# A change to a kernel

A Trainium2 kernel in raw Bass. Each change is traced through the code before it is run; then its result is given, and at the end why.

## The inputs

From the reference program:

~~~python
kernel_name = 'mk_xattn_seq_d4_seqx_r4_88f8f2'
~~~

The reference program's inputs, by name, type and shape:

~~~text
x: float32 [32, 128, 1024]
ctx_4096: float32 [32, 128, 1024]
mask_Bx1x4096_ff1: float32 [32, 1, 1024]
L0_xattn_W_in: float32 [384, 128]
L0_xattn_b_in: float32 [384]
L0_xattn_W_out: float32 [128, 128]
L0_xattn_b_out: float32 [128]
L1_xattn_Wq: float32 [1024, 1024]
L1_xattn_Aq: float32 [1024, 16]
L1_xattn_Bq: float32 [16, 1024]
L1_xattn_Wk: float32 [1024, 256]
L1_xattn_Ak: float32 [1024, 16]
L1_xattn_Bk: float32 [16, 256]
L1_xattn_Wv: float32 [1024, 256]
L1_xattn_Av: float32 [1024, 16]
L1_xattn_Bv: float32 [16, 256]
L1_xattn_Wo: float32 [1024, 1024]
L1_xattn_Ao: float32 [1024, 16]
L1_xattn_Bo: float32 [16, 1024]
L2_xattn_W_in: float32 [384, 128]
L2_xattn_b_in: float32 [384]
L2_xattn_W_out: float32 [128, 128]
L2_xattn_b_out: float32 [128]
L3_xattn_W1: float32 [6, 6]
L3_xattn_g1: float32 [6]
L3_xattn_b1: float32 [6]
L3_xattn_W2: float32 [3, 6]
L3_xattn_g2: float32 [3]
L3_xattn_b2: float32 [3]
L3_xattn_W3: float32 [1, 3]
L3_xattn_g3: float32 [1]
L3_xattn_b3: float32 [1]
~~~

## The kernel

This version passes the check below. Parts that the changes do not touch are left out, as marked.

~~~python
import numpy as np
import concourse.bass as bass
from concourse import mybir
from contextlib import ExitStack
B, C, T = 32, 128, 1024
H0, CHUNK = 8, 64
D0 = C // H0
NH, NKV = 32, 8
HD = T // NH
R = 16
LORA = 32.0 / 16.0
KNN = 30
# ... lines 13 to 15 left out
P = 128
NT = T // P
KC = T // P
ROUNDS = 4
PAIRS = NT * KNN
PIECES, PW = 5, PAIRS // 5
# ... lines 22 to 28 left out
def program(nc, x_in, ctx_in, mask_in, w_in, b_qkv, w_out, wq, wk, wv, wo, at, bq, bk, bv, bo,
            mlp_k, consts, out, NB=B):
    f32, u32, bf16 = mybir.dt.float32, mybir.dt.uint32, mybir.dt.bfloat16
    ALU, ACT, AX = mybir.AluOpType, mybir.ActivationFunctionType, mybir.AxisListType
    TOTAL = NB * PAIRS
# ... lines 34 to 42 stand in the diff
    NCH = COLS // CW
    PCH = PCOLS // CW
    stack = ExitStack()
    with stack:
        def sb(name, shape, dt=f32):
            return stack.enter_context(nc.sbuf_tensor(name, shape, dt))
        def sem(name):
            return stack.enter_context(nc.semaphore(name))
        table_dram = nc.dram_tensor("x3T_scratch", [NB, T, C], f32).ap()
# ... lines 52 to 58 stand in the diff
        Wq = arena[:, o:o + KC * T].rearrange("p (k n) -> p k n", k=KC); o += KC * T
        Wo = arena[:, o:o + KC * T].rearrange("p (k n) -> p k n", k=KC); o += KC * T
        Wk = arena[:, o:o + KC * 256].rearrange("p (k n) -> p k n", k=KC); o += KC * 256
        Wv = arena[:, o:o + KC * 256].rearrange("p (k n) -> p k n", k=KC); o += KC * 256
        tab_flat = arena[:, o:o + NT * C]
        o += NT * C
        xxrow = arena[:, o:o + T]; o += T
        SPARE = o
        o = 3 * B * PAIRS
        ctx = arena[:, o:o + T]
        X0 = arena[:, o + T:o + 2 * T]
        X1 = sb("X1", [P, T])
# ... lines 71 to 73 left out
        reg = sb("reg", [P, 3 * T + V1W + V2W])
        q_sb, kT = reg[:, 0:T], reg[:, T:2 * T]
        hT_flat = reg[:, 2 * T:3 * T]
        hT = hT_flat.rearrange("p (k n) -> p k n", k=KC)
        tab = hT_flat.rearrange("p (t r) -> p t r", t=NT)
        q1 = kT
        V1 = reg[:, 3 * T:3 * T + V1W].rearrange("p (h d) -> p h d", d=HD + 1)
        V2 = reg[:, 3 * T + V1W:3 * T + V1W + V2W].rearrange("p (c e d) -> p c e d", e=2, d=VW)
        kexp = sb("kexp", [P, 2048])
        OT = sb("OT", [P, T])
        ctxT = sb("ctxT", [P, NT, P])
        S01 = sb("S01", [P, 2 * T])
        S = [S01[:, n * T:(n + 1) * T] for n in range(2)]
        ET = sb("ET", [P, T])
# ... lines 88 to 91 left out
        roots_of = two(arena[:, SPARE:SPARE + 2 * PAIRS])
        sq_zy, factor = two(tab_flat[:, 0:2 * PAIRS]), two(tab_flat[:, 2 * PAIRS:4 * PAIRS])
        hyp, offset = sq_zy[:, 0, :], sq_zy[:, 1, :]
        pd01 = sb("pd01", [P, 2 * T])
        pd = [pd01[:, n * T:(n + 1) * T] for n in range(2)]
        gat = sb("gat", [P, 4 * T])
        OHW = OHROWS * 2 * P
        oh = [gat[:, :].bitcast(bf16)[:, n * OHW:(n + 1) * OHW] for n in range(NOH)]
        k1_plain = gat[:, 4 * T - 256:4 * T]
# ... lines 101 to 107 left out
        maskT = sb("maskT", [P, T])
# ... lines 109 to 123 left out
        WL = [sb(f"WL{n}", [P, 4 * P]) for n in range(2)]
        bL = sb("bL", [P, 2, 4])
        bqs = sb("bqs", [P, 2])
        bof = sb("bof", [P, 2])
        con = sb("con", [P, consts.shape[1]])
        ident = con[:, 0:128]
        parity = con[:, 128:130]
        ones96 = con[:, 130:226]
        iota_p = con[:, 226:227]
        blockmask = con[:, 227:231]
        headmask = con[:, 231:235]
        pairmask = con[:, 235:237]
        negone = con[:, 237:238]
        eps = con[:, 238:239]
        neg_part = con[96:102, 239:240]
        iota64 = con[:, 243:307]
# ... lines 140 to 148 left out
        LROWS = [slice(64 * r, 64 * r + R) for r in range(2)]
        loraA = [reg[rows, 0:3072] for rows in LROWS]
        loraO = [kexp[rows, 0:1024] for rows in LROWS]
        loraB = [gat[rows, 0:2560] for rows in LROWS]
        def pb(name, n):
            return stack.enter_context(nc.psum_tensor(name, [P, 512 * n], f32))
        SC = [pb("SCA", 2), pb("SCB", 2)]
        TP = pb("TP", 2)
        PD = pb("PD", 1)
        MISC = pb("MISC", 1)
        w_ld, lora_ps, lora_done, bo_ps, prep_done = (sem(n) for n in (
            "w_ld", "lora_ps", "lora_done", "bo_ps", "prep_done"))
        lora_ld = sem("lora_ld")
        w1_ld = [sem(f"w1_ld{n}") for n in range(4)]
        ctx_ld, x_ld, mask_ld, x3_st, table_st, sph_st = (sem(n) for n in (
            "ctx_ld", "x_ld", "mask_ld", "x3_st", "table_st", "sph_st"))
# ... lines 165 to 174 left out
        kexp_done, exp_done, et_evac, ot_evac, std_done, tab_done, sqrt_done, atan_done = (sem(n) for n in (
            "kexp_done", "exp_done", "et_evac", "ot_evac", "std_done", "tab_done", "sqrt_done", "atan_done"))
# ... lines 177 to 186 left out
        bias_ready, side_ready = sem("bias_ready"), sem("side_ready")
# ... lines 188 to 191 left out
        part_ld = [sem(f"part_ld{q}") for q in range(PARTS)]
        mlp_ld, stat_in, stat_ps, tstd_done, coef_done, h3_st, att_ld, att_lin, att_in, att_exp = (sem(n) for n in (
            "mlp_ld", "stat_in", "stat_ps", "tstd_done", "coef_done", "h3_st", "att_ld", "att_lin", "att_in", "att_exp"))
        l1_ready, l1_seen, h1_lin, h1_done, l2_ready, h2_done, a2_lin, a2_done, l3_ready, l3_seen, h3_done = (
            sem(n) for n in ("l1_ready", "l1_seen", "h1_lin", "h1_done", "l2_ready", "h2_done", "a2_lin", "a2_done",
# ... lines 197 to 203 left out
        chan = lambda rows, n, width: arena[0:rows, bass.ds(n * width, width)]
        hstat = reg[:, 0:2 * 6 * NCH].rearrange("p (j n) -> p j n", j=2)
        MK = kexp[:, 0:mlp_k.shape[1]]
        o = 0
        k1 = MK[0:GR, o:o + 5 * 2 * GR].rearrange("p (a n) -> p a n", a=5); o += 5 * 2 * GR
        k2 = MK[0:GR, o:o + 2 * GR].rearrange("p (h n) -> p h n", h=2); o += 2 * GR
        k3 = MK[0:GR, o:o + G]; o += G
        group_mean = MK[0:GR, o:o + GR]; o += GR
        all_mean = MK[0:G, o:o + P]; o += P
        g1, b1, g2, b2, g3, b3 = (MK[:, o + a:o + b] for a, b in ((0, 2), (2, 4), (4, 5), (5, 6), (6, 7), (7, 8)))
        L1w = ET[0:GR, 0:2 * GR]
        act2 = [S[0], S[1], pd[0]]
# ... lines 216 to 224 stand in the diff
        BD = [free[0:GROWS, n * UC * 64:(n + 1) * UC * 64].rearrange("r (h p j l) -> r h p j l", h=2, p=32, l=LV)
              for n in range(2)]
        WT = [w.rearrange("p (l c j) -> p l c j", l=LV, j=4) for w in (free[:, 8192:12288], reg[:, 0:4096])]
        X3D = [w.rearrange("p (l c) -> p l c", l=LV) for w in (free[:, 12288:14336], kexp[:, :])]
# ... lines 229 to 231 left out
        x3b = [ctx, X0]
# ... lines 233 to 237 left out
        attT = [TP[0:GROWS, n * 512:n * 512 + 256] for n in range(2)]
        FIN = [PD, MISC]
        hmv = small[:, 0:4].rearrange("p (j s) -> p j s", j=2)
        stat, mean, tstd, dev = (small[:, o:o + 2] for o in (4, 6, 8, 10))
# ... lines 242 to 252 left out
        def settle(eng):
            eng.sem_inc(waited, 1)
        WCHUNKS = [(W, kc, w) for W, w in ((Wk, NKV * HD), (Wv, NKV * HD), (Wq, T), (Wo, T)) for kc in range(KC)]
        A_OF = [{id(Wq): a[:, 0:1024], id(Wk): a[:, 1024:2048], id(Wv): a[:, 2048:3072], id(Wo): o}
                for a, o in zip(loraA, loraO)]
        B_OF = [{id(Wq): b[:, 0:1024], id(Wk): b[:, 1024:1280], id(Wv): b[:, 1280:1536], id(Wo): b[:, 1536:2560]}
                for b in loraB]
# ... lines 260 to 265 stand in the diff
                sp.dma_start(loraO[r], at[3, :, :]).then_inc(lora_ld, 16)
                for (lo, hi), d in (((0, 1024), bq), ((1024, 1280), bk), ((1280, 1536), bv), ((1536, 2560), bo)):
# ... lines 268 to 282 stand in the diff
                sp.dma_start(lo_dram, loT[:, :]).then_inc(lo_st, 16)
                sp.dma_start(idx_dram[b, :, :], idT[:, :]).then_inc(id_st, 16)
                sp.wait_ge(lo_st, i * 16 + 16)
                sp.wait_ge(id_st, i * 16 + 16)
# ... lines 287 to 302 left out
            with sp.Fori(0, NB // 2) as pair:
# ... lines 304 to 311 left out
            for q in range(1, PARTS - 1):
# ... lines 313 to 318 left out
            load_part(sp, PARTS - 1)
            for q in range(PARTS):
                sp.wait_ge(l3_seen, (q + 1) * PCH // 2)
                sp.dma_start(h3_dram[q, :, :, :, :].rearrange("f g p w -> (f g) (p w)"),
                             arena[0:G, q * PCOLS:(q + 1) * PCOLS]).then_inc(h3_st, 16)
                sp.wait_ge(h3_st, 16 * (q + 1))
                for f in range(PIECES):
                    sp.dma_start(att_part(q).rearrange("p (b f w) -> p b f w", f=PIECES, w=PW)[:, :, f, :],
# ... lines 327 to 344 left out
            with sp.Fori(0, NB // 2 - 1) as pair:
# ... lines 346 to 356 left out
        def _(pool):
# ... lines 358 to 426 left out
            def tangents(i, part=None):
# ... lines 428 to 433 left out
                if part in (None, 0):
# ... lines 435 to 439 left out
                    G_.tensor_tensor(flag, sph[:, 1, :], sph[:, 2, :], ALU.mult).then_inc(div_in, 1)
# ... lines 441 to 450 left out
            def turn(i):
                pool.wait_ge(atan_done, i + 1)
                settle(pool)
                G_.tensor_tensor(sph[:, 1:3, :], sph[:, 1:3, :], factor, ALU.mult).then_inc(turn_step, 1)
# ... lines 455 to 457 left out
                G_.tensor_tensor(sph[:, 2, :], sph[:, 2, :], offset, ALU.add).then_inc(sph_done, 1)
                pool.wait_ge(sph_done, i + 2)
                settle(pool)
            def consume(i, n):
# ... lines 462 to 476 left out
                G_.tensor_tensor(crd[:, n * OHROWS:(n + 1) * OHROWS, :, :].rearrange("p k a c -> p (k a) c"),
                                 prod[:, :, 0, :], prod[:, :, 1, :], ALU.add).then_inc(crd_done, 1)
# ... lines 479 to 482 left out
            def rounds(i):
# ... lines 484 to 511 left out
                def blend(s, y):
# ... lines 513 to 517 left out
                    G_.tensor_tensor(y[:, :], y[:, :], maskT[:, :], ALU.mult).then_inc(blend_step, 1)
                    pool.wait_ge(blend_step, i * 2 + s + 1)
                    settle(pool)
                    G_.tensor_tensor(X1[:, :], X1[:, :], X0[:, :], ALU.add).then_inc((sum_done, res_done)[s], 1)
# ... lines 522 to 554 left out
            with pool.Fori(0, NB // 2) as pair:
# ... lines 556 to 566 left out
            def split(i, par, k):
# ... lines 568 to 576 left out
                step(G_.tensor_scalar(Lf[par], idl[par], 1.0 / HV, -(0.5 - 0.5 / HV), ALU.mult, ALU.add))
                step(G_.tensor_scalar(Lf[par], Lf[par], ROUNDER, None, ALU.add))
                step(G_.tensor_scalar(Lf[par], Lf[par], -ROUNDER, None, ALU.add))
                step(G_.tensor_scalar(Ltmp, Lf[par], -float(HV), None, ALU.mult))
                G_.tensor_tensor(Hf[par], Ltmp, idl[par], ALU.add).then_inc(lh_done, 1)
            with pool.Fori(0, NB // 2) as pair:
                for odd in range(2):
                    split(pair * 2 + odd, odd, pair)
# ... lines 585 to 605 stand in the diff
                    pe.wait_ge(*behind)
                if part < 2:
                    last = mm(PD[0:96, :], ones96, X0[:, part * 512:(part + 1) * 512], start=True, stop=True)
                else:
                    for t in range(NT):
                        last = mm(PD[:, t:t + 1], X0[:, t * P:(t + 1) * P], negone, start=True, stop=True)
                last.then_inc(xx_ready, 1)
            def distance(b, t, h, behind=None):
                if behind:
                    pe.wait_ge(*behind)
                if t == 0 and h == 0:
                    pe.wait_ge(xx_evac, b * 3 + 3)
                    pe.wait_ge(xx_parts, b + 1)
                    pe.wait_ge(ctx_ld, b * 16 + 16)
                mm(PD[:, :], ctx[:, t * P:(t + 1) * P], ctx[:, h * 512:(h + 1) * 512], start=True, stop=False)
# ... lines 621 to 626 stand in the diff
                pe.wait_ge(gather_ready, i + 1)
                pe.wait_ge(nb_used, i * GROUPS + 1)
                for n, w in enumerate((lof, idxf)):
                    flat = w[:, :, :].rearrange("p t k -> p (t k)")
                    for half in range(2):
                        last = nc.tensor.transpose(MISC[0:GROWS, n * 256 + half * P:n * 256 + (half + 1) * P],
                                                   flat[:, half * GROWS:(half + 1) * GROWS], ident)
                last.then_inc(split_ready, 1)
            def fill(i, n, place, ahead=0):
                pe.wait_ge(oh_done, i * GROUPS + n + 1)
                pe.wait_ge(nb_used, i * GROUPS + n + 1 - ahead)
                for kk in range(OHROWS):
                    for half in range(2):
                        o = (2 * kk + half) * 3 * NT
                        for part in range(3):
                            last = mm(place[:, o:o + 3 * NT], oh[n % NOH][:, kk * 256 + half * P:kk * 256 + (half + 1) * P],
# ... lines 643 to 654 left out
            def rounds(i):
                def keys(s):
# ... lines 657 to 660 left out
                    for h in range(2):
                        last = mm(SC[1][:, h * 512:(h + 1) * 512], WL[s][:, 128:256], ctx[:, h * 512:(h + 1) * 512],
                                  start=True, stop=True)
                    last.then_inc(k_ready, 1)
                def queries(s):
# ... lines 666 to 669 left out
                    for h in range(2):
                        last = mm(SC[0][:, h * 512:(h + 1) * 512], WL[s][:, 0:128], ctx[:, h * 512:(h + 1) * 512],
                                  start=True, stop=True)
                    last.then_inc(q_ready, 1)
                def chunk_values(s):
                    pe.wait_ge(*((proj_evac, i * 2 + 1) if s else (oproj_used, i + 1)))
                    own = WL[s][:, 256:384].rearrange("p (q e d) -> p q e d", e=2, d=D0)
                    for n in range(T // CHUNK):
                        for h in range(2):
                            last = mm(TP[64 * h:64 * h + 64, n * 64:(n + 1) * 64],
                                      ctx[:, n * CHUNK:(n + 1) * CHUNK], own[:, :, h, :], start=True, stop=True)
                    last.then_inc(v_ready, 1)
                def turn_context():
                    pe.wait_ge(v2_evac, i * 2 + 1)
                    for t in range(NT):
                        last = nc.tensor.transpose(TP[:, t * P:(t + 1) * P], ctx[:, t * P:(t + 1) * P], ident)
                    last.then_inc(ctxT_ready, 1)
                def turn_hidden():
                    pe.wait_ge(v2_evac, i * 2 + 2)
                    pe.wait_ge(xl_done, i * 2 + 2)
                    for kc in range(KC):
                        last = nc.tensor.transpose(TP[:, kc * P:(kc + 1) * P], X1[:, kc * P:(kc + 1) * P], ident)
                    last.then_inc(hT_ready, 1)
                def full_keys():
                    pe.wait_ge(ctxT_evac, i + 1)
                    pe.wait_ge(et_evac, i * 24 + 12)
                    for c in range(2):
                        for kc in range(KC):
                            last = mm(SC[1][:, c * P:(c + 1) * P], Wk[:, kc, c * P:(c + 1) * P], ctxT[:, kc, :],
                                      start=(kc == 0), stop=(kc == KC - 1))
                    last.then_inc(k_ready, 1)
                def full_values():
                    pe.wait_ge(ctxT_evac, i + 1)
                    pe.wait_ge(et_evac, i * 24 + 12)
                    for kc in range(KC):
                        last = mm(SC[1][:, 512:768], ctxT[:, kc, :], Wv[:, kc, :], start=(kc == 0), stop=(kc == KC - 1))
# ... lines 706 to 714 left out
                def scores(s, g):
                    pe.wait_ge(et_evac, i * 24 + 8 * s + 2 * g + 2)
                    if s == 2:
# ... lines 718 to 720 left out
                        for b in range(2):
                            c = 2 * g + b
                            for half in range(2):
                                rows, o = slice(64 * half, 64 * half + 64), half * 512 + b * 256
# ... lines 725 to 740 left out
                    wide = kexp[:, (g % 2) * T:(g % 2 + 1) * T].rearrange("p (h t) -> p h t", h=4)
                    for j in range(4):
                        for half in range(2):
                            k = j ^ half
                            c, o, rows = 4 * g + k, half * 512 + (j // 2) * 256, slice(64 * half, 64 * half + 64)
# ... lines 746 to 932 left out
            with pe.Fori(0, NB // 2) as pair:
# ... lines 934 to 937 left out
            x3_half(NB, 1, (tab_done, NB * 2 + 1))
            split(NB)
            pe.wait_ge(split_evac, NB + 1)
# ... lines 941 to 953 stand in the diff
                pe.wait_ge(l1_seen, n + 1)
                first_layer(n, n % 2)
            for n in range(PCH - AHEAD, GROUPS):
                fill(NB, n, (MISC, PD)[n % 2], 1)
            def second_layer(n, u):
# ... lines 959 to 968 stand in the diff
                    pe.wait_ge(stat_in, 2 * l + n + 1)
                    if l < 2:
                        w = 2 - l
                        mm(PD[0:GR, 0:w], group_mean, stat[0:GR, 0:w], start=True, stop=True).then_inc(stat_ps, 1)
                    else:
# ... lines 974 to 991 stand in the diff
                for u in range(PCH // 2):
                    n = i * (PCH // 2) + u
                    pe.wait_ge(a2_done, n + 1)
                    pe.wait_ge(h3_done, n + 1)
                    for h in range(2):
                        last = mm(SC[u % 2][0:G, h * CW:(h + 1) * CW], k3, act2[u % 3][0:GR, h * CW:(h + 1) * CW],
# ... lines 998 to 1007 left out
            def chunk(i, c):
# ... lines 1009 to 1014 left out
                for p in range(16):
                    for h in range(2):
                        last = mm(SC[c % 2][64 * h:64 * h + 64, p * 64:(p + 1) * 64], A1[c % 2][:, h, p, :],
# ... lines 1018 to 1020 left out
            def final(i, par, k, half, piece):
# ... lines 1022 to 1027 left out
                for l in range(4 * piece, 4 * piece + 4):
                    for h in range(2):
                        last = mm(FIN[h][:, half * 256:(half + 1) * 256], X3D[par][64 * h:64 * h + 64, l, :],
# ... lines 1031 to 1065 left out
            with pe.Fori(0, (NB - 4) // 4) as four:
                for u in range(4):
                    aggregate(four * 4 + 2 + u, u % 2, four * 2 + 1 + u // 2)
            aggregate(NB - 2, 0, NB // 2 - 1)
            aggregate(NB - 1, 1, NB // 2 - 1, last=True)
# ... lines 1071 to 1080 stand in the diff
                    act.wait_ge(atan_in, b)
                if part < 2:
                    A(xxrow[0:96, part * 512:(part + 1) * 512], PD[0:96, :], ACT.Copy, scale=-0.5).then_inc(xx_evac, 1)
                else:
# ... lines 1085 to 1096 left out
            act.wait_ge(ctx_ld, 16)
            A(X0[:, :], ctx[:, :], ACT.Square).then_inc(sq_done, 1)
# ... lines 1099 to 1106 left out
            def rounds(i):
                def key_evacuate(s):
# ... lines 1109 to 1111 left out
                    A(kT, SC[1][:, :], ACT.Identity, bias=bL[:, s, 1:2]).then_inc(k_evac, 1)
                    act.wait_ge(k_evac, i * 3 + 2 * s + 1)
                def query_evacuate(s):
# ... lines 1115 to 1117 left out
                    A(q_sb, SC[0][:, :], ACT.Identity, bias=bqs[:, s:s + 1], scale=0.25).then_inc(q_evac, 1)
                def value_evacuate(s):
                    act.wait_ge(v_ready, i * 2 + s + 1)
                    for h in range(2):
                        rows = slice(64 * h, 64 * h + 64)
                        last = A(V2[rows, :, h, 0:D0], TP[rows, :].rearrange("p (c d) -> p c d", d=D0), ACT.Copy)
                    last.then_inc(v2_evac, 1)
                def expand(s, g):
                    act.wait_ge(scores_ready, i * 24 + 1 + max(0, 8 * s + 2 * g - 2))
                    for h in range(4):
                        o = (g % 2) * T + h * 256
                        last = A(kexp[:, o:o + 256], kT[:, g * 256:(g + 1) * 256], ACT.Copy, scale=headmask[:, h:h + 1])
                    last.then_inc(kexp_done, 1)
                def context_evacuate():
# ... lines 1132 to 1134 left out
                    A(ctxT[:, :, :].rearrange("p t c -> p (t c)"), TP[:, :], ACT.Copy).then_inc(ctxT_evac, 1)
                def hidden_evacuate():
                    act.wait_ge(table_st, i * 16 + 16)
                    act.wait_ge(hT_ready, i + 1)
                    A(hT_flat, TP[:, :], ACT.Copy).then_inc(hT_evac, 1)
                def full_key_evacuate():
                    act.wait_ge(k_ready, i * 3 + 2)
                    A(k1_plain, SC[1][:, 0:256], ACT.Copy).then_inc(k_evac, 1)
                    act.wait_ge(k_evac, i * 3 + 2)
                def full_value_evacuate():
                    act.wait_ge(v1_ready, i + 1)
                    A(V1[:, :, 0:HD], SC[1][:, 512:768].rearrange("p (h d) -> p h d", d=HD), ACT.Copy).then_inc(v1_evac, 1)
# ... lines 1147 to 1164 left out
                def evict(s, h):
# ... lines 1166 to 1168 left out
                    A(ET[:, o:o + 512], SC[h // 2 % 2][:, o:o + 512], ACT.Copy).then_inc(et_evac, 1)
# ... lines 1170 to 1188 left out
                def project_evacuate(s, y):
                    act.wait_ge(oproj_ready, i * 3 + s + 1)
                    A(y[:, :], TP[:, :], ACT.Identity, bias=bof[:, s:s + 1]).then_inc(proj_evac, 1)
# ... lines 1192 to 1202 left out
                def load_ahead():
                    act.wait_ge(pair_ready, i * 4 + 4)
                    act.dma_start(hT_flat, ctx_in[(i + 1) % NB, :, :]).then_inc(ahead_ld, 16)
                def load_context():
                    act.wait_ge(pd_evac, i * 16 + 16)
                    act.wait_ge(v_ready, i * 2 + 2)
                    act.dma_start(ctx[:, :], ctx_in[(i + 1) % NB, :, :]).then_inc(ctx_ld, 16)
# ... lines 1210 to 1353 left out
            act.sem_inc(h1_lin, 2)
            act.sem_inc(h3_done, 2)
            def norm_root(l, rows):
                act.wait_ge(stat_ps, 2 * l + 2)
                w = 2 if l == 0 else 1
                A(tstd[0:rows, 0:w], PD[0:rows, 0:w], ACT.Sqrt, bias=eps[0:rows, :]).then_inc(tstd_done, 1)
                act.wait_ge(coef_done, l + 2)
            norm_root(0, GR)
            with act.Fori(0, NCH // 2) as i:
                for u in range(2):
                    n = i * 2 + u
                    act.wait_ge(l1_ready, n + NCH + 1)
                    act.wait_ge(l2_ready, n + 1)
                    for h in range(2):
                        last = A(S[u][0:GR, h * CW:(h + 1) * CW], SC[u][0:GR, h * CW:(h + 1) * CW], ACT.Identity,
                                 scale=gain[0:GR, h:h + 1], bias=shift[0:GR, h:h + 1])
                    last.then_inc(h1_lin, 1)
            norm_root(1, GR)
            def second_norm(n, u):
                act.wait_ge(l3_ready, n + 1)
                settle(act)
                A(act2[u % 3][0:GR, :], chan(GR, n, 2 * CW), ACT.Identity,
                  scale=gain[0:GR, 2:3], bias=shift[0:GR, 2:3]).then_inc(a2_lin, 1)
            def logits(n, u):
                act.wait_ge(l3_ready, n + 4)
                settle(act)
                A(chan(G, n, 2 * CW), SC[u % 2][0:G, :], ACT.Copy).then_inc(h3_done, 1)
            def third_part(first, last):
                for u in range(PCH // 2):
                    if not last or u + 2 < PCH // 2:
# ... lines 1384 to 1387 left out
            if PARTS > 1:
                with act.Fori(0, PARTS - 1) as i:
                    third_part(i * (PCH // 2), False)
            third_part((PARTS - 1) * (PCH // 2), True)
            norm_root(2, P)
            act.wait_ge(att_ld, 16 * PIECES * PARTS)
            for q in range(PARTS):
# ... lines 1395 to 1398 left out
            for q in range(PARTS):
                exponentials(q)
            def blocks(i, v, part):
                half, w = v // 2, v % 2
                if part == 0:
                    act.wait_ge(ba_done, i * 2 + half + 5)
                    act.wait_ge(chunk_ready, i * 8 + 2 * v + 2)
                src = BA[half].rearrange("r (h p) l -> r h p l", h=2)[:, :, 32 * w:32 * w + 32, :]
                for j in (2 * part, 2 * part + 1):
                    last = A(BD[v % 2][:, :, :, j, :], src, ACT.Copy, scale=blockmask[0:GROWS, j:j + 1])
                if part:
                    last.then_inc(bd_done, 1)
            def columns(i, c):
# ... lines 1412 to 1415 left out
                A(WT[half][:, :, c % 4 * 16:c % 4 * 16 + 16, :].rearrange("p l c j -> p l (c j)"),
                  SC[c % 2][:, :].rearrange("p (n l) -> p l n", l=LV), ACT.Copy).then_inc(wt_done, 1)
            def aggregate(i, last=False):
                for v in (1, 2):
                    blocks(i, v, 0)
                    blocks(i, v, 1)
                    columns(i, 2 * v - 2)
                    columns(i, 2 * v - 1)
                blocks(i, 3, 0)
                columns(i, 4)
                blocks(i, 3, 1)
                columns(i, 5)
                if not last:
                    blocks(i + 1, 0, 0)
                    blocks(i + 1, 0, 1)
# ... lines 1431 to 1434 left out
            blocks(0, 0, 0)
            blocks(0, 0, 1)
            with act.Fori(0, NB // 4 - 1) as four:
# ... lines 1438 to 1443 left out
        def _(dve):
            V = nc.vector
            dve.sem_inc(nb_used, 1)
            dve.sem_inc(topk_done, 1)
            dve.sem_inc(oproj_used, 1)
            dve.sem_inc(xl_done, 1)
# ... lines 1450 to 1462 stand in the diff
                V.tensor_copy(side[:, 64 * h:64 * h + 64], con[96:102, 240 + h:241 + h].broadcast_to([6, 64]))
            V.tensor_copy(row_sel[:, :], con[0:96, 242:243].broadcast_to([96, P])).then_inc(side_ready, 1)
            V.memset(V2[:, :, :, 0:D0], 0.0)
# ... lines 1466 to 1471 stand in the diff
                settle(dve)
                V.tensor_scalar(oh[n % NOH], oh[n % NOH], iota_p, None, ALU.is_equal).then_inc(oh_done, 1)
            def consume(i, n, place):
                dve.wait_ge(nb_ready, i * GROUPS + n + NOH + 1)
# ... lines 1476 to 1479 left out
                pairs = slice(2 * n * OHROWS, 2 * (n + 1) * OHROWS)
                V.tensor_tensor(prod[:, :, :, :],
                                place[:, 0:6 * OHROWS * NT].rearrange("p (k h c) -> p k h c", c=3, h=NT),
                                hm[:, pairs, :].unsqueeze(3).broadcast_to([P, 2 * OHROWS, NT, 3]),
                                ALU.mult).then_inc(nb_used, 1)
# ... lines 1485 to 1491 left out
            def rounds(i):
# ... lines 1493 to 1497 left out
                def search(t, lo, hi):
                    buf, found = pd[t % 2], search_step[t % 2]
                    for n in range(lo, hi):
# ... lines 1501 to 1520 left out
                def mask_bias():
                    dve.wait_ge(mask_ld, i * 48 + 48)
                    V.tensor_scalar(mbias[:, :], mraw, 0.0, neg_part, ALU.is_le, ALU.mult).then_inc(bias_ready, 1)
                def front(s, g):
                    keys = P if s == 2 else CHUNK
                    rows = T // keys
                    dve.wait_ge(scores_ready, i * 24 + 8 * s + 2 * g + 3)
                    V.reduce_max(mx[g % 2][:, 0:rows], SC[g % 2][:, :].rearrange("p (r k) -> p r k", k=keys), AX.X,
                                 negate=True).then_inc(front_done, 1)
                def normalise(n):
# ... lines 1531 to 1533 left out
                    rows = T // (CHUNK if n < 8 else P)
                    width = 256 // rows
                    got = TP[:, n % 2 * 512:n % 2 * 512 + rows * (width + 1)].rearrange("p (r d) -> p r d", d=width + 1)
                    step(V.reciprocal(sm[n % 2][:, 0:rows], got[:, :, width]))
                    V.tensor_tensor(on[n % 2][:, :].rearrange("p (r d) -> p r d", d=width), got[:, :, 0:width],
                                    sm[n % 2][:, 0:rows].unsqueeze(2).broadcast_to([P, rows, width]), ALU.mult)\
                        .then_inc(norm_done, 1)
                def full_residual():
# ... lines 1542 to 1544 left out
                    step(V.tensor_tensor(X0[:, :], SC[0][:, :], X1[:, :], ALU.add))
# ... lines 1546 to 1554 left out
                def scaled(n):
                    dve.wait_ge(std_done, i * 2 + n + 1)
                    step(V.reciprocal(rstd[:, :], std[:, :]))
                    V.scalar_tensor_tensor(drop[:, :], mv[:, 0:1], -1.0, rstd[:, :], ALU.mult, ALU.mult).then_inc(scale_done, 1)
# ... lines 1559 to 1652 left out
            dve.sem_inc(l1_seen, 2)
# ... lines 1654 to 1660 left out
            def stats(n, u):
# ... lines 1662 to 1665 left out
                last.then_inc(l1_seen, 1)
# ... lines 1667 to 1706 left out
            dve.wait_ge(l1_seen, NCH + 2)
            batch_norm(0, GR, GR, g1, b1)
            def leaky(buf, n, lin, done):
                s = buf[0:GR, :]
                dve.wait_ge(lin, n)
                V.scalar_tensor_tensor(s, s, 0.2, s, ALU.mult, ALU.max).then_inc(done, 1)
            def second_stats(n, u):
# ... lines 1714 to 1716 left out
                V.tensor_copy(chan(GR, n, CW), TP[0:GR, u * CW:(u + 1) * CW]).then_inc(h2_done, 1)
# ... lines 1718 to 1725 left out
            dve.wait_ge(h2_done, NCH + 2)
# ... lines 1727 to 1744 left out
            dve.wait_ge(l3_seen, NCH // 2)
            batch_norm(2, G, P, g3, b3)
            rows = GB * NT
            parts = [(att_part(q).rearrange("p (r k) -> p r k", k=KNN), att_mx[:, q * rows:(q + 1) * rows])
                     for q in range(PARTS)]
            def shifted(q):
# ... lines 1751 to 1754 left out
                V.tensor_tensor(a, a, m.unsqueeze(2).broadcast_to([P, rows, KNN]), ALU.subtract).then_inc(att_in, 1)
# ... lines 1756 to 1762 left out
            def normalise(i, par):
                dve.wait_ge(attT_ready, i + 1)
                settle(dve)
                V.tensor_tensor(attn[par], att[:, bass.ds(i * PAIRS, PAIRS)].rearrange("p (t k) -> p t k", k=KNN),
                                att_mx[:, bass.ds(i * NT, NT)].unsqueeze(2).broadcast_to([P, NT, KNN]),
                                ALU.mult).then_inc(attn_done, 1)
            def weights(i, par, half):
# ... lines 1770 to 1774 left out
                cols = slice(half * P, (half + 1) * P)
                for l in range(LV):
                    last = V.scalar_tensor_tensor(BA[half][:, :, l], Lf[par][:, cols], float(l), attT[par][:, cols],
                                                  ALU.is_equal, ALU.mult)
# ... lines 1779 to 1788 left out
            def finish(i, par, k):
# ... lines 1790 to 1793 left out
                place = lambda w, h: w.rearrange("p (t h c) -> p t h c", h=2, c=64)[:, :, h, :]
                for h in range(2):
                    got = FIN[h][:, :].rearrange("p (a c j) -> p a j c", a=2, j=4)
                    sides = [place(w, h).rearrange("p (a j) c -> p a j c", a=2) for w in (ob[par], x3b[par])]
                    last = V.tensor_tensor(sides[0], got, sides[1], ALU.add)
# ... lines 1799 to 1824 left out
            with dve.Fori(0, (NB - 4) // 4) as four:
# ... lines 1826 to 1829 left out
def constants():
    p = np.arange(P)
    c = np.zeros((P, 307), np.float32)
    c[:, 0:128] = np.eye(P)
    c[:, 128:130] = p[:, None] // 64 == np.arange(2)[None, :]
    c[:, 130:226] = 1.0
    c[:, 226] = p
    c[:, 227:231] = p[:, None] // KNN == np.arange(4)[None, :]
    c[:, 231:235] = p[:, None] // D0 % 4 == np.arange(4)[None, :]
    c[:, 235:237] = p[:, None] // HD % 2 == np.arange(2)[None, :]
    c[:, 237] = -1.0
    c[:, 238] = EPS
    c[:, 243:307] = np.arange(64)[None, :]
    rest = np.float32(NEG)
    for n in range(3):
        part = (rest.view(np.uint32) & np.uint32(0xFFFF0000)).view(np.float32)
        c[96 + n, 239] = c[99 + n, 239] = part
        rest = np.float32(rest - part)
        c[96 + n, 240] = c[99 + n, 241] = 1.0
        c[32 * n, 242] = 1.0
    assert rest == 0
    return c
# ... lines 1852 to 1880 stand in the diff
    parts += [np.full((P, 1), g(n)[0], np.float32) for n in ("g3", "b3")]
    return np.concatenate([np.pad(a, ((0, P - a.shape[0]), (0, 0))) for a in parts], axis=1)
def layout(d):
    g = lambda n: np.asarray(d[n])
    t = lambda a: np.ascontiguousarray(a)
    heads = np.arange(T).reshape(2, 4, NH // NKV, HD).transpose(0, 2, 1, 3).reshape(-1)
    bias = np.stack([np.concatenate([g(f"L{l}_xattn_b_in").reshape(3, C), g(f"L{l}_xattn_b_out").reshape(1, C)])
                     for l in (0, 2)])
    return {
        "x": t(g("x")), "ctx": t(g("ctx_4096")), "mask": t(g("mask_Bx1x4096_ff1")),
        "w_in": t(np.stack([g(f"L{l}_xattn_W_in").T for l in (0, 2)])),
        "b_qkv": t(bias.transpose(2, 0, 1)),
        "w_out": t(np.stack([g(f"L{l}_xattn_W_out").T for l in (0, 2)])),
        "wq": t(g("L1_xattn_Wq")[:, heads]), "wk": t(g("L1_xattn_Wk")), "wv": t(g("L1_xattn_Wv")), "wo": t(g("L1_xattn_Wo")[heads]),
        "at": t(np.stack([g(f"L1_xattn_A{n}").T for n in "qkv"] + [g("L1_xattn_Ao")[heads].T])),
        "bq": t(g("L1_xattn_Bq")[:, heads]), "bk": t(g("L1_xattn_Bk")), "bv": t(g("L1_xattn_Bv")), "bo": t(g("L1_xattn_Bo")),
        "mlp_k": mlp_layout(d),
        "consts": constants(),
    }
def kernel(**inputs):
# ... lines 1901 to 1904 left out
    aps = [nc.dram_tensor(f"in_{n}", a.shape, mybir.dt.from_np(a.dtype), kind="ExternalInput").ap()
           for n, a in arrays.items()]
    out = nc.dram_tensor("out", (B, C, T), mybir.dt.float32, kind="ExternalOutput").ap()
# ... lines 1908 to 1910 left out
~~~

## The check

Each version is built for the chip and then run in the instruction-level simulator with its race detector on. The run must end, and the outputs must be finite and agree with the reference within bounds. A version can fail by a data race, a semaphore race, a deadlock, NaN or inf, wrong values, a read of memory that it has not written, or a refusal by the build. The simulator fills memory that was never written with NaN and refuses most reads of bytes that still belong to an earlier tile.

## Change 1, to the kernel above

~~~diff
--- before.py
+++ after.py
@@ -34,9 +34,7 @@
     GB = min(8, NB)
     PARTS = NB // GB
     G = PIECES * GB
-    GR = P
-    HALF = G // 2
-    HR = 3 * HALF
+    GR = 3 * G
     PCOLS = P * PW
     COLS = PARTS * PCOLS
     CW = 512
@@ -52,7 +50,7 @@
         idx_dram = nc.dram_tensor("index_scratch", [NB, GROWS, 2 * P], f32).ap()
         lo_dram = nc.dram_tensor("low_scratch", [GROWS, 2 * P], bf16).ap()
         x3_dram = nc.dram_tensor("x3_scratch", [NB, P, T], f32).ap()
-        sph_dram = nc.dram_tensor("sph_scratch", [PARTS, 2, 3, PIECES, GB // 2, P, PW], f32).ap()
+        sph_dram = nc.dram_tensor("sph_scratch", [PARTS, 3, PIECES, GB, P, PW], f32).ap()
         h3_dram = nc.dram_tensor("logit_scratch", [PARTS, PIECES, GB, P, PW], f32).ap()
         arena = sb("arena", [P, 3 * B * PAIRS + 2 * T])
         o = 0
@@ -216,9 +214,8 @@
         att = arena[:, 0:TOTAL]
         att_part = lambda q: att[:, q * GB * PAIRS:(q + 1) * GB * PAIRS]
         def load_part(eng, q):
-            for a in range(2):
-                eng.dma_start(arena[64 * a:64 * a + HR, q * PCOLS:(q + 1) * PCOLS],
-                              sph_dram[q, a, :, :, :, :, :].rearrange("c f g p w -> (c f g) (p w)")).then_inc(part_ld[q], 16)
+            eng.dma_start(arena[0:GR, q * PCOLS:(q + 1) * PCOLS],
+                          sph_dram[q, :, :, :, :, :].rearrange("c f g p w -> (c f g) (p w)")).then_inc(part_ld[q], 16)
         LV, HV = 16, 64
         UC = 64
         free = arena[:, B * PAIRS:]
@@ -260,6 +257,12 @@
         N_WLD = 16 * 6
         @BLK.sync
         def _(sp):
+            for n in range(2):
+                sp.dma_start(WL[n][:, 0:384], w_in[n, :, :]).then_inc(w_ld, 16)
+            sp.dma_start(WL[0][:, 384:512], w_out[0, :, :]).then_inc(w_ld, 16)
+            sp.dma_start(WL[1][:, 384:512], w_out[1, :, :]).then_inc(w_ld, 16)
+            sp.dma_start(bL[:, :, :], b_qkv).then_inc(w_ld, 16)
+            sp.dma_start(con[:, :], consts).then_inc(w_ld, 16)
             for r in range(2):
                 sp.dma_start(loraA[r].rearrange("r (n k) -> r n k", n=3), at[0:3, :, :].rearrange("n r k -> r n k"))\
                     .then_inc(lora_ld, 16)
@@ -268,15 +271,9 @@
                     sp.dma_start(loraB[r][:, lo:hi], d).then_inc(lora_ld, 16)
             for n, (W, d) in enumerate(((Wk, wk), (Wv, wv), (Wq, wq), (Wo, wo))):
                 sp.dma_start(W, d.rearrange("(k p) n -> p k n", p=P)).then_inc(w1_ld[n], 16)
-            for n in range(2):
-                sp.dma_start(WL[n][:, 0:384], w_in[n, :, :]).then_inc(w_ld, 16)
-            sp.dma_start(WL[0][:, 384:512], w_out[0, :, :]).then_inc(w_ld, 16)
-            sp.dma_start(WL[1][:, 384:512], w_out[1, :, :]).then_inc(w_ld, 16)
-            sp.dma_start(bL[:, :, :], b_qkv).then_inc(w_ld, 16)
-            sp.dma_start(con[:, :], consts).then_inc(w_ld, 16)
             def store_spherical(i, b):
                 sp.wait_ge(sph_done, i + 2)
-                sp.dma_start(sph_dram[b // GB, b % GB // (GB // 2), :, :, b % (GB // 2), :, :].rearrange("c f p w -> p (c f) w"),
+                sp.dma_start(sph_dram[b // GB, :, :, b % GB, :, :].rearrange("c f p w -> p (c f) w"),
                              sph[:, :, :].rearrange("p c (f w) -> p (c f) w", w=PW)).then_inc(sph_st, 16)
             def spread(i, b, spherical_of):
                 sp.wait_ge(split_evac, i + 1)
@@ -585,21 +582,10 @@
         @BLK.tensor
         def _(pe):
             mm = nc.tensor.matmul
-            pe.wait_ge(lora_ld, 16 * 12)
-            for n, (W, kc, w) in enumerate(WCHUNKS):
-                if n >= 2:
-                    pe.wait_ge(lora_done, n - 1)
-                for c in range(0, w, 512):
-                    r = c // 512 if w > 512 else n % 2
-                    last = mm(SC[n % 2][:, c:min(c + 512, w)], A_OF[r][id(W)][:, kc * P:(kc + 1) * P],
-                              B_OF[r][id(W)][:, c:min(c + 512, w)], start=True, stop=True)
-                last.then_inc(lora_ps, 1)
             pe.wait_ge(w_ld, N_WLD)
             for n in range(2):
                 last = mm(MISC[:, n:n + 1], WL[n][:, 384:512], bL[:, n, 2:3], start=True, stop=True)
             last.then_inc(bo_ps, 1)
-            pe.wait_ge(prep_done, 1)
-            pe.wait_ge(side_ready, 1)
             def norms(b, part, behind=None):
                 pe.wait_ge(sq_done, b + 1)
                 if behind:
@@ -621,6 +607,17 @@
                 mm(PD[:, :], row_sel, xxs[:, h * 512:(h + 1) * 512], start=False, stop=True).then_inc(pd_ready, 1)
             for part in range(3):
                 norms(0, part, (xx_evac, part) if part else None)
+            pe.wait_ge(lora_ld, 16 * 12)
+            for n, (W, kc, w) in enumerate(WCHUNKS):
+                if n >= 2:
+                    pe.wait_ge(lora_done, n - 1)
+                for c in range(0, w, 512):
+                    r = c // 512 if w > 512 else n % 2
+                    last = mm(SC[n % 2][:, c:min(c + 512, w)], A_OF[r][id(W)][:, kc * P:(kc + 1) * P],
+                              B_OF[r][id(W)][:, c:min(c + 512, w)], start=True, stop=True)
+                last.then_inc(lora_ps, 1)
+            pe.wait_ge(prep_done, 1)
+            pe.wait_ge(side_ready, 1)
             for h in range(2):
                 distance(0, 0, h, (pd_evac, 1) if h else None)
             def split(i):
@@ -941,13 +938,11 @@
             pe.wait_ge(tab_done, NB * 2 + 2)
             def first_layer(n, u):
                 for h in range(2):
-                    for a in range(2):
-                        rows, o = slice(64 * a, 64 * a + HR), 64 * a
-                        last = mm(SC[u][o:o + 64, h * CW:(h + 1) * CW], L1w[rows, h * GR + 64 * a:h * GR + 64 * a + 64],
-                                  arena[rows, n * CW:(n + 1) * CW], start=True, stop=True)
+                    last = mm(SC[u][0:GR, h * CW:(h + 1) * CW], L1w[:, h * GR:(h + 1) * GR], chan(GR, n, CW),
+                              start=True, stop=True)
                 last.then_inc(l1_ready, 1)
             pe.wait_ge(coef_done, 1)
-            pe.wait_ge(part_ld[0], 32)
+            pe.wait_ge(part_ld[0], 16)
             for n in range(PCH):
                 if n >= AHEAD:
                     fill(NB, n - AHEAD, (MISC, PD)[(n - AHEAD) % 2], 1)
@@ -959,10 +954,8 @@
                 pe.wait_ge(h1_done, n + 1)
                 pe.wait_ge(h2_done, n + 1)
                 for h in range(2):
-                    for a in range(2):
-                        rows = slice(64 * a, 64 * a + HR)
-                        last = mm(TP[64 * a:64 * a + 64, u * CW:(u + 1) * CW], k2[rows, h, 64 * a:64 * a + 64],
-                                  S[u][rows, h * CW:(h + 1) * CW], start=(h == 0), stop=(h == 1))
+                    last = mm(TP[0:GR, u * CW:(u + 1) * CW], k2[:, h, :], S[u][0:GR, h * CW:(h + 1) * CW],
+                              start=(h == 0), stop=(h == 1))
                 last.then_inc(l2_ready, 1)
             def norm_sums(l):
                 for n in range(2):
@@ -974,18 +967,26 @@
                         mm(PD[:, 0:1], all_mean, stat[0:G, 0:1], start=True, stop=True).then_inc(stat_ps, 1)
             pe.sem_inc(l2_ready, 2)
             pe.sem_inc(l3_ready, 3)
+            def first_pass(lo, hi):
+                with pe.Fori(lo, hi) as i:
+                    for u in range(2):
+                        pe.wait_ge(l1_seen, i * 2 + u + 1)
+                        first_layer(i * 2 + u, u)
             for q in range(1, PARTS):
-                pe.wait_ge(part_ld[q], 32)
-                for n in range(q * PCH, (q + 1) * PCH):
-                    pe.wait_ge(l1_seen, n + 1)
-                    first_layer(n, n % 2)
+                pe.wait_ge(part_ld[q], 16)
+                first_pass(q * PCH // 2, (q + 1) * PCH // 2)
             norm_sums(0)
             pe.wait_ge(coef_done, 2)
             first_layer(0, 0)
-            for n in range(NCH - 1):
-                pe.wait_ge(h1_lin, n + 2)
-                first_layer(n + 1, (n + 1) % 2)
-                second_layer(n, n % 2)
+            with pe.Fori(0, NCH // 2 - 1) as i:
+                for u in range(2):
+                    n = i * 2 + u
+                    pe.wait_ge(h1_lin, n + 2)
+                    first_layer(n + 1, 1 - u)
+                    second_layer(n, u)
+            pe.wait_ge(h1_lin, NCH)
+            first_layer(NCH - 1, 1)
+            second_layer(NCH - 2, 0)
             second_layer(NCH - 1, 1)
             norm_sums(1)
             with pe.Fori(0, PARTS) as i:
@@ -1071,10 +1072,10 @@
         @BLK.scalar
         def _(act):
             A = nc.scalar.activation
+            act.dma_start(ctx[:, :], ctx_in[0, :, :]).then_inc(ctx_ld, 16)
             act.wait_ge(w_ld, N_WLD)
             for n in range(2):
                 A(bqs[:, n:n + 1], bL[:, n, 0:1], ACT.Copy, scale=0.25)
-            act.dma_start(ctx[:, :], ctx_in[0, :, :]).then_inc(ctx_ld, 16)
             def norms(b, part, reused=True):
                 act.wait_ge(xx_ready, b * 3 + part + 1)
                 if part == 0 and reused:
@@ -1450,13 +1451,6 @@
             dve.sem_inc(bias_ready, 1)
             dve.sem_inc(res_done, 1)
             V.memset(V1[:, :, HD:HD + 1], 1.0)
-            for n, (W, kc, w) in enumerate(WCHUNKS):
-                if kc == 0:
-                    dve.wait_ge(w1_ld[n // KC], 16)
-                dve.wait_ge(lora_ps, n + 1)
-                V.scalar_tensor_tensor(W[:, kc, :], SC[n % 2][:, 0:w], LORA, W[:, kc, :],
-                                       ALU.mult, ALU.add).then_inc(lora_done, 1)
-            dve.wait_ge(lora_done, len(WCHUNKS))
             dve.wait_ge(w_ld, N_WLD)
             dve.wait_ge(bo_ps, 1)
             for h in range(2):
@@ -1466,6 +1460,13 @@
             for e in range(2):
                 V.tensor_copy(V2[:, :, e, D0], parity[:, e:e + 1].broadcast_to([P, 64]))
             V.tensor_tensor(bof[:, :], MISC[:, 0:2], bL[:, :, 3], ALU.add).then_inc(prep_done, 1)
+            for n, (W, kc, w) in enumerate(WCHUNKS):
+                if kc == 0:
+                    dve.wait_ge(w1_ld[n // KC], 16)
+                dve.wait_ge(lora_ps, n + 1)
+                V.scalar_tensor_tensor(W[:, kc, :], SC[n % 2][:, 0:w], LORA, W[:, kc, :],
+                                       ALU.mult, ALU.add).then_inc(lora_done, 1)
+            dve.wait_ge(lora_done, len(WCHUNKS))
             dve.wait_ge(prep_done, 1)
             def onehot(i, n):
                 dve.wait_ge(oh_ld[n % NOH], i * (16 * GROUPS // NOH) + 16 * (n // NOH) + 16)
@@ -1852,29 +1853,17 @@
 def mlp_layout(d):
     g = lambda n: np.asarray(d[f"L3_xattn_{n}"])
     groups = PIECES * min(8, np.asarray(d["x"]).shape[0])
-    half = groups // 2
-    n = np.arange(groups)
-    place = lambda c: n % 8 // 4 * 64 + c * half + n // 8 * 4 + n % 4
-    def blocks(w, wide=True):
-        outs = w.shape[1]
-        k = np.zeros((P, (outs + 2) // 3 * P if wide else groups), w.dtype)
-        for c in range(3):
-            for o in range(outs):
-                k[place(c), o // 3 * P + place(o % 3) if wide else n] = w[c, o]
-        return k
-    def rep(v):
-        r = np.zeros((P, 1), v.dtype)
-        for c in range(3):
-            r[place(c), 0] = v[c]
-        return r
+    def blocks(w):
+        k = np.zeros((w.shape[0], groups, w.shape[1], groups), w.dtype)
+        for n in range(groups):
+            k[:, n, :, n] = w
+        return k.reshape(w.shape[0] * groups, -1)
     w1, w2, w3 = g("W1"), g("W2"), g("W3")
+    rep = lambda v: np.repeat(v, groups)[:, None]
     parts = [blocks(w1[:, 0:3].T), blocks(w1[:, 3:6].T)]
     parts += [blocks(np.stack([w1[:, 3 + c]] * 3)) for c in range(3)]
-    parts += [blocks(w2[:, 0:3].T), blocks(w2[:, 3:6].T), blocks(w3.T, wide=False)]
-    mean = np.zeros((P, P), np.float32)
-    for c in range(3):
-        mean[np.ix_(place(c), place(c))] = np.float32(1.0) / np.float32(groups)
-    parts += [mean]
+    parts += [blocks(w2[:, 0:3].T), blocks(w2[:, 3:6].T), blocks(w3.T)]
+    parts += [np.repeat(np.repeat(np.eye(3, dtype=np.float32), groups, 0), groups, 1) / np.float32(groups)]
     full = np.zeros((P, P), np.float32)
     full[0:groups, :] = 1.0 / groups
     parts += [full] + [rep(v) for n in ("g1", "b1") for v in (g(n)[0:3], g(n)[3:6])] + [rep(g("g2")), rep(g("b2"))]
~~~

### Trace

1. Hunks in order.
- `GR` goes from `P` to `3 * G`, and `HALF` and `HR` go.
- `sph_dram` loses its half axis. `load_part` becomes one DMA on `part_ld[q]`.
- The six `w_ld` DMAs move ahead of `lora_ld` and `w1_ld`. `store_spherical` is re-indexed.
- On PE, the bias matmul and `norms(0, part)` move ahead of the LoRA loop. The waits on `prep_done` and `side_ready` follow that loop.
- `first_layer` and `second_layer` use one matmul per `h` on `SC[u]` and `TP`. The `part_ld` waits drop to 16, and two Python loops become `Fori`.
- ACT issues the `ctx` DMA first. DVE runs its LoRA loop after the `prep_done` increment. `mlp_layout` is rebuilt.

2. Shapes. NB=32 gives GB=8, PARTS=4, G=40 and GR=120. PW=48, PCOLS=6144, PCH=12, NCH=48. Partition slices `0:GR` start at 0 and hold 120 rows, which is legal in SBUF and PSUM. Each matmul writes 512 fp32 columns, one bank.

3. Does the packed constant match its views? `w1[:,0:3].T` is (3,6), so `blocks` gives 120 x 240. Two of those and three stacked ones make 1200 columns, equal to `5 * 2 * GR`. The two `w2` blocks are 120 columns each, which is `2 * GR`. `w3.T` gives 40 = G. The group mean is 120 x 120, `full` is 128 wide, and eight columns follow. The total is 1736, inside `kexp` at 2048. All parts are padded to P rows. The views agree.

4. Does the row order match? The load flattens `(c f g)`, so row = c*40 + f*8 + g. `k[:, n, :, n]` gives row c*40+n and column o*40+n, with n = f*8+g. `h3_dram` is stored as `(f g)`, the same n. `g1` is split as channels 0:3 and 3:6, and `np.repeat(v, 40)` puts channel c at c*40. The mean divides by 40 inside a channel block. Values stay right.

5. The store view `c f p w -> p (c f) w` has f stride GB*P*PW and c stride five times that, so the merge is valid. Image b goes to part b//8, slot b%8. Reader and writer cover the same 120 rows.

6. `part_ld[q]` receives 16 from one DMA, and PE waits 16 for part 0 and each later part. A 120-row DMA runs on 15 engines, but the Trainium skill says the sequencer writes the remainder, so 16 still means landed. Any hidden wait on `part_ld` would be in omitted lines; none is printed.

7. The first pass for q=1 runs i=6..11, so n=12..23 with waits on `l1_seen` of 13..24. For q=3, i=18..23 and n=36..47. `l1_seen` starts at 2, so n+1 means chunk n-2 was read, the previous user of `SC[n%2]`. The parity u equals n%2. This matches the unrolled form.

8. The second pass has i=0..22, n=0..45, with waits n+2 = 2..47. The tail waits 48, runs `first_layer(47, 1)`, `second_layer(46, 0)`, then `second_layer(47, 1)`. At a middle trip n=21: wait 23, layer one on chunk 22 into `SC[0]`, layer two on chunk 21 from `S[1]`. No chunk is lost. In `second_layer` only h=0 starts the bank, so the h=1 matmul adds onto it. Each `TP` half is its own bank, and `h2_done` still guards its reuse.

9. Start-up loads. `w_ld` still totals 6*16 and `lora_ld` 12*16. `loraA` ends at column 3072 of `reg`, where V1 starts, so the early V1 and V2 memsets do not touch bytes being loaded. `xxrow` begins at arena column 21504, past the last weight column 20480. X0 lies beyond 23040.

10. Can the new start deadlock? PE waits `w_ld`, writes MISC and increments `bo_ps`, then `norms` needs `sq_done`, which ACT gives after its own `ctx` DMA. ACT evacuates PD and counts `xx_evac`. DVE needs only `w_ld` and `bo_ps` to reach `prep_done`, then meets PE in the LoRA loop. There is no cycle. `norms` reads `ones96` and `negone` from `con`, covered by PE's `w_ld` wait, so it needs neither `prep_done` nor `side_ready`. MISC is read by DVE while PE writes PD and SC, which are different banks.

11. What did `prep_done` carry before? DVE used to raise it after `dve.wait_ge(lora_done, len(WCHUNKS))`. Now it rises earlier. PE's last LoRA wait is `lora_done >= 30` at n=31. So DVE may still read `SC[0]` for n=30 and `SC[1]` for n=31, and write Wo rows for kc 6 and 7, when PE leaves the loop. Wk, Wv and Wq are covered by 30. The first Wo use comes after exchanges with DVE such as `front_done` and the norms.

12. Which PE write to SC comes next? `distance(0, 0, h)` writes PD only, but it first waits `xx_parts >= 1`. `keys(0)` and `queries(0)` then write SC. If DVE produces `xx_parts` for image 0, its queue order places that after its own wait for all 32 evacuations, and SC is ordered. If Pool or ACT produces it, order depends on the waits at the head of `keys` and `queries`. Both the producer of `xx_parts` and those waits are left out. The counts DVE raises at its head (`oproj_used`, `xl_done`, `res_done` among them) would not help.

13. Do ACT's early writes reach LoRA operands? `kT` and `q_sb` overlap `loraA`, but they follow `k_ready` and `q_ready`, which PE gives after the LoRA matmuls. The printed `norms` write goes to `xxrow`. The places of `xxs`, `side` and `row_sel` are in omitted lines. An alias with `gat` or `kexp` there would race with the LoRA loads; no printed line shows one.

14. Weighing. The MLP relayout, loop counts and store layout all close. The riskiest new access is PE's first write to SC after the LoRA loop against DVE's last two evacuations. The printed line that may close it is `pe.wait_ge(xx_parts, b + 1)` in `distance`, given a DVE producer behind the `lora_done` wait. Failing that, a data race on SC would be met first, near the start. No printed line proves the race, so a pass is forecast, with clear doubt at that point.

Verdict before the run: it passes the check (chance of passing: 60 in 100).

### Result

The version failed with a data race.

~~~text
PsumBankConflict: PSUM bank conflict (core 0): PE WRITE(SCB) and the earlier DVE READ(SCB) both use PSUM bank 2, partitions 0-31, and nothing orders them: the earlier instruction is DVE instruction #40 and engine PE is only synchronized with DVE instructions through #38.
Prior Instruction I-11583 : DVE TensorScalarPtr wait:S[lora_ps]>=32 out=[dt.float32@arena_set+15360:[[25088, 128], [1, 1024]]] in=[dt.float32@SCB_set:[[1024, 128], [1, 1024]], 2, dt.float32@arena_set+15360:[[25088, 128], [1, 1024]]] op0=AluOpType.mult reverse0=False op1=AluOpType.add reverse1=False apply_transpose=False is_tensor_scalar_addr=False is_scalar_tensor_tensor=True is_tensor_tensor_scan=False negate_second_output=False  update:S[lora_done]++1
Current Instruction I-1913 :  PE Matmult wait:S[et_evac]>=R[PE_tmp_1910] out=[dt.float32@SCB_set:[[1024, 128], [1, 512]]] in=[dt.float32@arena_set+23040:[[25088, 128], [1, 512]], dt.float32@WL0_set+128:[[512, 128], [1, 128]]] start_tensor_calc=True stop_tensor_calc=True tile_size=(128, 128) tile_position=(0, 0) 
~~~

## Trying a fix

Step 11 found it. DVE #40, waiting `lora_ps>=32`, is chunk n=31, reading `SCB`; #38 is n=29, matching PE's last `lora_done` wait of 30. The early `prep_done` no longer adds n=30 and 31. PE needs the full `lora_done` count, which also covers `SC[0]` and Wo.

~~~diff
--- before.py
+++ after.py
@@ -617,4 +617,5 @@
                               B_OF[r][id(W)][:, c:min(c + 512, w)], start=True, stop=True)
                 last.then_inc(lora_ps, 1)
+            pe.wait_ge(lora_done, len(WCHUNKS))
             pe.wait_ge(prep_done, 1)
             pe.wait_ge(side_ready, 1)
~~~

`WCHUNKS` has four weights of eight chunks, so the wait asks for 32, and DVE raises `lora_done` once per chunk. All 32 `lora_ps` increments come before it in PE order, so no cycle forms. Every later PE write to SC then follows the last evacuation, and every weight read follows its update. What remains is a fault hidden behind the first, in a left-out waiter on `prep_done` or in the relaid MLP, whose printed counts close. Chance of passing: 85 in 100.

The patched version passed the check.

The run confirms that the added wait on `lora_done` for all 32 chunks removes the race and that no other fault shows behind it; the patched version was not run on a chip. The patch cures the fault and keeps the rest of the change. Standing ahead of `distance`, it also holds back two calls that write only PD, so it could equally stand right after them, before the first later write to SC.

## Why change 1 failed

The deciding rule is on the PSUM page of the Trainium skill: a PE write and a DVE read of one bank and quadrant need an order between them. Before the change `prep_done` and `side_ready` both rose after `dve.wait_ge(lora_done, len(WCHUNKS))`, so either wait on PE covered the whole loop. By that page an overlap raises `PSUM_COLLISION` and the read mostly returns wrong data, so a chip would be harmed whenever the two overlap.

The trace in hindsight. Step 11 named the exposed evacuations and step 12 the write that comes next. Step 12 then let `xx_parts` stand as a possible order, and step 14 rested the pass on it, "given a DVE producer behind the `lora_done` wait". The message refutes that assumption: PE had already passed the wait on `xx_parts` in `distance`, and still was ordered only behind the evacuation of n = 29.

The printed code already pointed the other way. The diff removed a proven order, by raising both `prep_done` and `side_ready` ahead of the moved loop, and added nothing in its place. That should have outweighed a semaphore whose producer was never established. The patched version restores the order with the one count that covers all 32 chunks. The counts in steps 3, 6, 7 and 8 hold.

To carry over. When a producer's loop moves behind an increment that used to follow it, list what each wait on that semaphore covered, and check that the last trips of a two-slot loop (here 31 and 32 of 32) are still waited for before the slots are reused.
